# A change to a kernel

A Trainium2 kernel in Tile for eight cores. Each change is traced through the code before it is run; then its result is given, and at the end why.

## The inputs

From the reference program:

~~~python
kernel_name = 'mk_prb_d2_jaxref_r4_8b3d3a'
~~~

The reference program's inputs, by name, type and shape, before any split over the cores:

~~~text
L0_attn_x: bfloat16 [8, 1024, 256]
L0_attn_Wq: bfloat16 [256, 256]
L0_attn_Wk: bfloat16 [256, 256]
L0_attn_Wv: bfloat16 [256, 256]
L0_attn_Wo: bfloat16 [256, 256]
L0_ffn_W_gate: bfloat16 [256, 8]
L0_ffn_b_gate: bfloat16 [8]
L0_ffn_W1: bfloat16 [8, 256, 256]
L0_ffn_b1: bfloat16 [8, 256]
L0_ffn_W2: bfloat16 [8, 256, 256]
L0_ffn_b2: bfloat16 [8, 256]
L1_attn_Wq: bfloat16 [256, 256]
L1_attn_Wk: bfloat16 [256, 256]
L1_attn_Wv: bfloat16 [256, 256]
L1_attn_Wo: bfloat16 [256, 256]
L1_attn_bo: bfloat16 [256]
L1_ffn_We: bfloat16 [8, 256, 256]
L1_ffn_be: bfloat16 [8, 256]
L1_ffn_Wg: bfloat16 [256, 8]
L1_ffn_bg: bfloat16 [8]
~~~

## The kernel

This version passes the check below.

~~~python
from concourse import mybir, bass
AF = mybir.ActivationFunctionType
ALU = mybir.AluOpType
bf = mybir.dt.bfloat16
f32 = mybir.dt.float32
u32 = mybir.dt.uint32
NO_SYNC = mybir.DependencyInfo(mybir.DependencyClass.NoSync, mybir.DependencyReason.DATA)
def input_shard_spec():
    return {"L0_attn_x": (("core_a", "core_b", "hbm"), None, None)}
class K:
    def __init__(self, tc, ins, out):
        self.tc, self.nc, self.ins, self.out = tc, tc.nc, ins, out
    def consts(self):
        nc, cp = self.nc, self.cp
        ident = self.ident = cp.tile([128, 128], bf, name="ident")
        nc.gpsimd.memset(ident[:], 1.0)
        nc.gpsimd.affine_select(ident[:], ident[:], pattern=[[-1, 128]], compare_op=ALU.is_equal, fill=0.0, base=0, channel_multiplier=1)
        par = cp.tile([128, 4], f32, name="par")
        self.even = cp.tile([128, 1], f32, name="even")
        self.odd = cp.tile([128, 1], f32, name="odd")
        nc.gpsimd.memset(par[:], 1.0)
        nc.gpsimd.affine_select(par[:], par[:], pattern=[[-32, 4]], compare_op=ALU.is_ge, fill=0.0, base=0, channel_multiplier=1)
        nc.gpsimd.affine_select(par[:], par[:], pattern=[[32, 4]], compare_op=ALU.is_ge, fill=0.0, base=15, channel_multiplier=-1)
        nc.vector.reduce_sum(self.even[:], par[:], axis=mybir.AxisListType.X)
        nc.vector.tensor_scalar(self.odd[:], self.even[:], -1.0, 1.0, op0=ALU.mult, op1=ALU.add)
        self.mhalf = cp.tile([128, 4], f32, name="mhalf")
        nc.gpsimd.memset(self.mhalf[:], -0.5)
        self.iota = cp.tile([128, 8], f32, name="iota")
        self.V = []
        for l in range(2):
            v = cp.tile([128, 8, 16, 17], bf, name=f"V{l}")
            self.V.append(v)
        nc.gpsimd.memset(self.V[0][:, :, :, 16:17], 1.0)
        self.wpad = []
        for l in range(2):
            w = cp.tile([128, 4, 128], bf, name=f"wpad{l}")
            self.wpad.append(w)
    def load(self):
        nc, cp, ins = self.nc, self.cp, self.ins
        self.x = []
        xv = ins["L0_attn_x"][0].rearrange("(i p) d -> p i d", p=128)
        for g in range(2):
            self.x.append(cp.tile([128, 4, 256], bf, name=f"x{g}"))
        stage = self.stp.tile([128, 32, 256], bf, name="stage")
        self.raw = {}
        def attn_w(l, i, n, eng):
            t = stage[:, 8 * l + 2 * i:8 * l + 2 * i + 2, :]
            eng.dma_start(out=t, in_=ins[f"L{l}_attn_{n}"][:, :].rearrange("(a p) m -> p a m", p=128))
            self.raw[n, l] = t
        nc.sync.dma_start(out=self.x[0][:, 0:2, :], in_=xv[:, 0:2, :])
        nc.scalar.dma_start(out=self.x[0][:, 2:4, :], in_=xv[:, 2:4, :])
        attn_w(0, 0, "Wq", nc.sync)
        attn_w(0, 1, "Wk", nc.scalar)
        attn_w(0, 2, "Wv", nc.sync)
        nc.scalar.dma_start(out=self.x[1][:], in_=xv[:, 4:8, :])
        self.Wg, self.bg = [], []
        self.brow = []
        for l in range(2):
            self.Wg.append(cp.tile([128, 2, 8], bf, name=f"Wg{l}"))
            self.bg.append(cp.tile([128, 8], bf, name=f"bg{l}"))
            self.brow.append(cp.tile([128, 256], bf, name=f"brow{l}"))
        self.b1 = cp.tile([128, 8, 2], bf, name="b1")
        self.b2 = cp.tile([8, 256], bf, name="b2")
        self.W1 = cp.tile([128, 8, 2, 256], bf, name="W1")
        self.W2 = cp.tile([128, 8, 2, 256], bf, name="W2")
        self.We = cp.tile([128, 8, 2, 256], bf, name="We")
        self.bpad = stage[:, 16:24, :].rearrange("p e (a c) -> p e a c", c=128)
        def gate_w(l, wn, bn):
            nc.sync.dma_start(out=self.Wg[l][:], in_=ins[wn][:, :].rearrange("(a p) e -> p a e", p=128))
            nc.sync.dma_start(out=self.bg[l][:], in_=ins[bn][:].partition_broadcast(128))
        def big(t, n):
            v = ins[n][:, :, :].rearrange("e (a p) h -> p e a h", p=128)
            for q in range(4):
                nc.sync.dma_start(out=t[:, 2 * q:2 * q + 2], in_=v[:, 2 * q:2 * q + 2])
        gate_w(0, "L0_ffn_W_gate", "L0_ffn_b_gate")
        big(self.W1, "L0_ffn_W1")
        nc.sync.dma_start(out=self.b1[:], in_=ins["L0_ffn_b1"][:, :].rearrange("e (a p) -> p e a", p=128))
        nc.sync.dma_start(out=self.b2[:], in_=ins["L0_ffn_b2"][:, :])
        attn_w(0, 3, "Wo", nc.sync)
        big(self.W2, "L0_ffn_W2")
        for i, n in enumerate(("Wq", "Wk", "Wv", "Wo")):
            attn_w(1, i, n, nc.sync)
        gate_w(1, "L1_ffn_Wg", "L1_ffn_bg")
        big(self.We, "L1_ffn_We")
    def late_consts(self):
        nc = self.nc
        for l in range(2):
            nc.gpsimd.memset(self.wpad[l][:], 0.0)
            nc.gpsimd.memset(self.wpad[l][:, :, 8:9], 1.0)
            nc.gpsimd.memset(self.brow[l][:], 0.0)
        nc.sync.dma_start(out=self.brow[1][0:8, :], in_=self.ins["L1_ffn_be"][:, :])
        nc.sync.dma_start(out=self.brow[1][8:9, :], in_=self.ins["L1_attn_bo"][:].unsqueeze(0))
        for e in range(8):
            nc.gpsimd.memset(self.iota[:, e:e + 1], float(e))
        nc.gpsimd.memset(self.V[1][:, :, :, 16:17], 1.0)
        nc.gpsimd.memset(self.bpad, 0.0)
        for e in range(8):
            nc.gpsimd.tensor_copy(self.bpad[:, e, :, e:e + 1], self.b1[:, e, :].unsqueeze(2))
        yield 0.0
    def gtile(self, shape, dt, name):
        return self.gp.tile(shape, dt, name=name, tag="g")
    def transpose_weights(self, l, names, evac):
        nc = self.nc
        for n in names:
            raw = self.raw[n, l]
            ps = self.gtile([128, 2, 256], bf, "wT_ps")
            for mb in range(2):
                for nb in range(2):
                    nc.tensor.transpose(ps[:, mb, nb * 128:(nb + 1) * 128], raw[:, nb, mb * 128:(mb + 1) * 128], self.ident[:])
            t = self.cp.tile([128, 2, 256], bf, name=f"{n}T{l}")
            evac(t[:], ps[:])
            self.WT[n, l] = t
            yield 0.4
    def bias_prep(self):
        nc = self.nc
        bp = self.bpad
        self.nb1 = self.cp.tile([128, 8, 2], f32, name="nb1")
        nc.vector.tensor_scalar(self.nb1[:], self.b1[:], -1.0, None, op0=ALU.mult)
        ps = self.gtile([128, 256], f32, "b2ps")
        for e in range(8):
            for hb in range(2):
                nc.tensor.matmul(ps[:], bp[:, e, hb, :], self.W2[:, e, hb, :], start=(e + hb == 0), stop=(e == 7 and hb == 1))
        nc.vector.tensor_tensor(self.brow[0][0:8, :], ps[0:8, :], self.b2[:], op=ALU.add)
        yield 0.9
    def ln_proj(self, l, h):
        nc = self.nc
        g, o = h // 2, 2 * (h % 2)
        first = l == 0 and h == 0
        src = self.x[g] if l == 0 else self.r[0, g]
        st = self.sp.tile([128, 2, 6], f32, name="st")
        mv = self.sp.tile([128, 2, 2], f32, name="mv")
        ve = self.sp.tile([128, 2], f32, name="ve")
        rs = self.sp.tile([128, 2], f32, name="rs")
        xn = self.wp.tile([128, 2, 256], bf, name="xn")
        for i in range(2):
            nc.vector.bn_stats(st[:, i, :], src[:, o + i, :])
            nc.vector.bn_aggr(mv[:, i, :], st[:, i, :])
        nc.vector.tensor_scalar(ve[:], mv[:, :, 1], 1e-5, None, op0=ALU.add)
        nc.gpsimd.tensor_tensor(rs[:], ve[:], self.mhalf[:, 0:2], op=ALU.pow)
        for i in range(2):
            nc.vector.tensor_scalar(xn[:, i, :], src[:, o + i, :], mv[:, i, 0:1], rs[:, i:i + 1], op0=ALU.subtract, op1=ALU.mult)
        yield 0.2
        ps = self.gtile([128, 2, 256], bf, "xT_ps")
        for i in range(2):
            for c in range(2):
                nc.tensor.transpose(ps[:, c, i * 128:(i + 1) * 128], xn[:, i, c * 128:(c + 1) * 128], self.ident[:])
        if h % 2 == 0:
            self.xT[l, g] = self.xp.tile([128, 2, 512], bf, name="xT")
        xT = self.xT[l, g][:, :, o * 128:(o + 2) * 128]
        nc.vector.tensor_copy(xT, ps[:])
        yield 0.3
        for f in range(2):
            fs = slice(f * 128, (f + 1) * 128)
            pqk = self.gtile([128, 2, 256], f32, "pqk")
            for j, n in enumerate(("Wq", "Wk")):
                for mb in range(2):
                    nc.tensor.matmul(pqk[:, j, :], self.WT[n, l][:, mb, fs], xT[:, mb, :], start=(mb == 0), stop=(mb == 1))
            q = self.qp.tile([128, 2, 256], bf, name="q")
            k = self.kp.tile([128, 256], bf, name="k")
            nc.vector.tensor_scalar(q[:, 0, :], pqk[:, 0, :], self.even[:], None, op0=ALU.mult)
            if first:
                nc.scalar.activation(q[:, 1, :], pqk[:, 0, :], AF.Copy, scale=self.odd[:])
            else:
                nc.vector.tensor_scalar(q[:, 1, :], pqk[:, 0, :], self.odd[:], None, op0=ALU.mult)
            nc.vector.tensor_copy(k[:], pqk[:, 1, :])
            self.Q[l, h, f], self.Kt[l, h, f] = q, k
            yield 0.53
        pv = self.gtile([128, 2, 256], f32, "pv")
        for j in range(2):
            for mb in range(2):
                nc.tensor.matmul(pv[:, j, :], xT[:, mb, j * 128:(j + 1) * 128], self.WT["Wv", l][:, mb, :], start=(mb == 0), stop=(mb == 1))
        nc.vector.tensor_copy(self.V[l][:, 2 * h:2 * h + 2, :, 0:16], pv[:].rearrange("p j (h d) -> p j h d", d=16))
        yield 0.53
    def scores(self, slot):
        nc = self.nc
        l, h, f, kb = slot
        q0 = 128 if kb == 2 * h + 1 else 0
        S = [self.Sp.tile([128, 2, 512], f32, name="S")[:, :, 0:2 * (256 - q0)] for _ in range(2)]
        K, Q = self.Kt[l, kb // 2, f], self.Q[l, h, f]
        for r in (2, 3, 0, 1):
            rr = slice(32 * r, 32 * r + 32)
            nc.tensor.matmul(S[r // 2][:, r % 2, :], K[rr, (kb % 2) * 128:(kb % 2 + 1) * 128], Q[rr, :, q0:256],
                             start=True, stop=True, tile_position=(32 * r, 0))
        return S
    def exps(self, slot, S):
        nc = self.nc
        l, h, f, kb = slot
        w = 128 if kb == 2 * h + 1 else 256
        P = []
        for s in range(2):
            p = self.pp.tile([128, 2, 2, w], bf, name="P", tag="P")
            nc.scalar.activation(p[:].rearrange("p r a q -> p r (a q)"), S[s], AF.Exp, scale=0.25)
            if kb >= 2 * h:
                ap = p[:, :, :, 0:128]
                nc.gpsimd.affine_select(ap, ap, pattern=[[0, 2], [0, 2], [1, 128]], compare_op=ALU.is_ge, fill=0.0, base=0, channel_multiplier=-1)
            P.append(p)
        return P
    def pv(self, l, h, f, Ps):
        nc = self.nc
        O = self.gtile([128, 2, 8, 17], f32, "O")
        first, n = True, 0
        for kb in range(2 * h + 2):
            while len(Ps) < min(kb + 2, 2 * h + 2):
                yield None
            P = Ps[kb]
            last = kb == 2 * h + 1
            for qi in ((1,) if last else (0, 1)):
                for hh in range(8):
                    r, par = hh // 2, hh % 2
                    col = 0 if last else 128 * qi
                    nc.tensor.matmul(O[:, qi, hh, :], P[r // 2][:, r % 2, par, col:col + 128], self.V[l][:, kb, 8 * f + hh, :],
                                     start=first, stop=(kb == 2 * h + qi), skip_group_check=True)
                    first = False
            if kb % 2:
                yield 0.8
        la = self.lall[:, l, h, f]
        rl = self.sp.tile([128, 2, 8], f32, name="rl")
        if f == 0:
            self.osb[l, h] = self.op.tile([128, 2, 256], bf, name="osb")
        nc.vector.tensor_scalar(la, O[:, :, :, 16], 1e-12, None, op0=ALU.max)
        nc.vector.reciprocal(rl[:], la)
        nc.vector.tensor_tensor(self.osb[l, h][:, :, f * 128:(f + 1) * 128].rearrange("p q (h d) -> p q h d", d=16),
                                O[:, :, :, 0:16], rl[:].unsqueeze(3).to_broadcast([128, 2, 8, 16]), op=ALU.mult)
    def attention(self):
        slots = [(l, h, f, kb) for l in range(2) for h in range(4) for f in range(2) for kb in range(2 * h + 2)]
        Ps = {}
        while slots[0][:3] not in self.Q:
            self.step()
        S = self.scores(slots[0])
        for n, slot in enumerate(slots):
            self.slot = n
            l, h, f, kb = slot
            u = slot[:3]
            Ps.setdefault(u, []).append(self.exps(slot, S))
            if n + 1 < len(slots):
                nx = slots[n + 1]
                while nx[:3] not in self.Q:
                    self.step()
                S = self.scores(nx)
            if kb == (0 if u == slots[-1][:3] else 2 * h + 1):
                self.pvq.append((u, self.pv(*u, Ps[u])))
            self.fill(self.credit)
        self.slot += 1
        while self.pvq:
            self.pump()
    def gate(self, l, g):
        nc = self.nc
        xT = self.xT[l, g]
        ps = self.gtile([128, 4, 8], f32, "lg_ps")
        for i in range(4):
            for mb in range(2):
                nc.tensor.matmul(ps[:, i, :], xT[:, mb, i * 128:(i + 1) * 128], self.Wg[l][:, mb, :], start=(mb == 0), stop=(mb == 1))
        lg = self.sp.tile([128, 4, 8], f32, name="lg")
        nc.vector.tensor_tensor(lg[:], ps[:], self.bg[l][:].unsqueeze(1).to_broadcast([128, 4, 8]), op=ALU.add)
        mx = self.sp.tile([128, 4, 8], f32, name="mx")
        ix = self.sp.tile([128, 4, 8], u32, name="ix")
        for i in range(4):
            nc.vector.max(mx[:, i, :], lg[:, i, :])
            nc.vector.max_index(ix[:, i, :], mx[:, i, :], lg[:, i, :])
        yield 0.25
        ixf = self.sp.tile([128, 4, 2], f32, name="ixf")
        nc.vector.tensor_copy(ixf[:], ix[:, :, 0:2])
        if l == 0:
            gv = mx
        else:
            gv = self.sp.tile([128, 4, 2], f32, name="gv")
            d = self.sp.tile([128, 4], f32, name="d")
            ed = self.sp.tile([128, 4], f32, name="ed")
            nc.vector.tensor_tensor(d[:], mx[:, :, 1], mx[:, :, 0], op=ALU.subtract)
            nc.scalar.activation(ed[:], d[:], AF.Exp)
            nc.vector.tensor_scalar(d[:], ed[:], 1.0, None, op0=ALU.add)
            nc.vector.reciprocal(gv[:, :, 0], d[:])
            nc.vector.tensor_tensor(gv[:, :, 1], gv[:, :, 0], ed[:], op=ALU.mult)
        wa = self.sp.tile([128, 4, 8], f32, name="wa")
        wb = self.sp.tile([128, 4, 8], f32, name="wb")
        for i in range(4):
            nc.vector.tensor_scalar(wa[:, i, :], self.iota[:], ixf[:, i, 0:1], gv[:, i, 0:1], op0=ALU.is_equal, op1=ALU.mult)
            nc.vector.tensor_scalar(wb[:, i, :], self.iota[:], ixf[:, i, 1:2], gv[:, i, 1:2], op0=ALU.is_equal, op1=ALU.mult)
        yield 0.1
        wpad = self.wpad[l]
        nc.vector.tensor_tensor(wpad[:, :, 0:8], wa[:], wb[:], op=ALU.add)
        pt = self.gtile([128, 4, 128], bf, "wT2_ps")
        for i in range(4):
            nc.tensor.transpose(pt[:, i, :], wpad[:, i, :], self.ident[:])
        wT = self.wp.tile([128, 512], bf, name="wT")
        nc.vector.tensor_copy(wT[:], pt[:].rearrange("p i t -> p (i t)"))
        dr = self.drp.tile([8, 512], bf, name=f"wd{l}{g}")
        nc.sync.dma_start(out=dr[:, :], in_=wT[0:8, :])
        wbc = self.bp.tile([128, 8, 512], bf, name="wbc")
        nc.sync.dma_start(out=wbc[:], in_=dr[:, :].partition_broadcast(128))
        self.wT[l, g], self.wbc[l, g] = wT, wbc
        yield 0.3
    def moe(self, l, g):
        nc = self.nc
        xT, wT, wbc = self.xT[l, g], self.wT[l, g], self.wbc[l, g]
        hs = self.hp.tile([128, 8, 2, 512], bf, name="hs")
        for e in range(8):
            if l == 0:
                for hb in range(2):
                    ph = self.gtile([128, 512], f32, "ph")
                    for mb in range(2):
                        nc.tensor.matmul(ph[:], self.W1[:, e, mb, hb * 128:(hb + 1) * 128], xT[:, mb, :], start=(mb == 0), stop=(mb == 1))
                    nc.vector.scalar_tensor_tensor(hs[:, e, hb, :], ph[:], self.nb1[:, e, hb:hb + 1], wbc[:, e, :], op0=ALU.max, op1=ALU.mult)
                    yield 0.53
            else:
                nc.vector.tensor_tensor(hs[:, e], xT[:], wbc[:, e, :].unsqueeze(1).to_broadcast([128, 2, 512]), op=ALU.mult)
                yield 0.1
        W = self.W2 if l == 0 else self.We
        src = self.x[g] if l == 0 else self.r[0, g]
        r = self.rp.tile([128, 4, 256], f32, name="r")
        for i in range(4):
            ts = slice(i * 128, (i + 1) * 128)
            py = self.gtile([128, 256], f32, "py")
            nc.tensor.matmul(py[:], wT[:, ts], self.brow[l][:], start=True, stop=False)
            for e in range(8):
                for hb in range(2):
                    nc.tensor.matmul(py[:], hs[:, e, hb, ts], W[:, e, hb, :], start=False, stop=(e == 7 and hb == 1))
                if e % 2:
                    yield 0.55
            nc.vector.tensor_tensor(r[:, i, :], py[:], src[:, i, :], op=ALU.add)
        self.r[l, g] = r
    def fin(self, l, h):
        nc = self.nc
        g, o = h // 2, 2 * (h % 2)
        osb, r = self.osb[l, h], self.r[l, g]
        pt = self.gtile([128, 2, 2, 128], bf, "oT_ps")
        for c in range(2):
            for j in range(2):
                nc.tensor.transpose(pt[:, j, c, :], osb[:, j, c * 128:(c + 1) * 128], self.ident[:])
        oT = self.wp.tile([128, 2, 2, 128], bf, name="oT")
        nc.vector.tensor_copy(oT[:], pt[:])
        yield 0.3
        po = self.gtile([128, 2, 256], f32, "po")
        for j in range(2):
            for c in range(2):
                nc.tensor.matmul(po[:, j, :], oT[:, j, c, :], self.WT["Wo", l][:, c, :], start=(c == 0), stop=(c == 1))
        if l == 0:
            dst = r[:, o:o + 2, :]
        else:
            self.ob[h] = self.obp.tile([128, 2, 256], bf, name="ob")
            dst = self.ob[h][:]
        nc.vector.tensor_tensor(dst, po[:], r[:, o:o + 2, :], op=ALU.add)
        yield 0.3
        if l == 1:
            self.share(h)
            yield 0.1
    def share(self, h):
        tc, nc = self.tc, self.nc
        ev = self.ep.tile([128, 8, 2, 256], bf, name="ev")
        with tc.collective(replica_groups=[list(range(8))], shared_outs=[ev[:]], sems=1) as cc:
            inc = cc.remote_dma_broadcast_einops(ev[:], self.ob[h][:], remote_sem=cc.sems[0], repeat="R p i d -> S p R i d")
            cc.wait_inc(cc.sems[0], inc, acquire=[ev[:]])
        for i in range(2):
            t = 256 * h + 128 * i
            (nc.sync, nc.scalar)[i].dma_start(out=self.out[:, t:t + 128, :].rearrange("r p d -> p r d"), in_=ev[:, :, i, :])
    def add(self, name, gen):
        self.queue.append((name, gen))
    def step(self):
        while self.queue:
            name, gen = self.queue[0]
            c = next(gen, None)
            if c is not None:
                return c
            print("filler", name, "done at", self.slot)
            self.queue.pop(0)
    def pump(self):
        while self.pvq:
            key, gen = self.pvq[0]
            self.need(f"p{key[0]}{key[1]}")
            c = next(gen, -1)
            if c != -1:
                return c
            self.pvq.pop(0)
            if key[2] == 1:
                self.done(*key[:2])
    def fill(self, cost):
        self.bank = min(self.bank + cost, 1.5 * cost)
        while self.bank > 0:
            a = self.step()
            b = self.pump()
            if a is None and b is None:
                break
            self.bank -= (a or 0) + (b or 0)
    def need(self, name):
        if any(n == name for n, _ in self.queue): print("FORCED", name, self.slot, [n for n, _ in self.queue])
        while any(n == name for n, _ in self.queue):
            self.step()
    def run(self):
        from contextlib import ExitStack
        tc, nc = self.tc, self.nc
        with ExitStack() as es:
            pool = lambda n, b: es.enter_context(tc.sbuf_pool(name=n, bufs=b))
            self.cp, self.sp, self.wp = pool("const", 1), pool("small", 2), pool("work", 2)
            self.xp, self.qp, self.kp = pool("xT", 3), pool("q", 6), pool("k", 12)
            self.pp, self.op = pool("P", 26), pool("osb", 3)
            self.bp, self.hp, self.rp = pool("wbc", 1), pool("hs", 1), pool("r", 3)
            self.stp = pool("stage", 1)
            self.ep, self.obp = pool("ev", 2), pool("ob", 2)
            self.drp = es.enter_context(tc.tile_pool(name="dr", bufs=1, space=bass.MemoryType.DRAM))
            self.Sp = es.enter_context(tc.psum_pool(name="S", bufs=3))
            self.gp = es.enter_context(tc.psum_pool(name="g", bufs=2))
            self.WT, self.xT, self.Q, self.Kt = {}, {}, {}, {}
            self.osb, self.wT, self.wbc, self.r, self.ob = {}, {}, {}, {}, {}
            self.queue, self.pvq, self.bank, self.credit, self.slot = [], [], 0.0, 1.4, 0
            self.load()
            self.consts()
            self.lall = self.cp.tile([128, 2, 4, 2, 2, 8], f32, name="lall")
            with tc.manual_schedule(engines={mybir.EngineType.PE}):
                self.main()
    def done(self, l, h):
        ve = lambda o, i: self.nc.vector.tensor_copy(o, i)
        if (l, h) == (0, 0):
            self.add("f00", self.fin(0, 0))
        elif (l, h) == (0, 1):
            self.add("f01", self.fin(0, 1))
            self.add("wT1", self.transpose_weights(1, ("Wq", "Wk", "Wv", "Wo"), ve))
            self.add("p10", self.ln_proj(1, 0))
            self.add("p11", self.ln_proj(1, 1))
            self.add("g01", self.gate(0, 1))
            self.add("m01", self.moe(0, 1))
        elif (l, h) == (0, 2):
            self.add("f02", self.fin(0, 2))
            self.add("p12", self.ln_proj(1, 2))
        elif (l, h) == (0, 3):
            self.add("f03", self.fin(0, 3))
            self.add("p13", self.ln_proj(1, 3))
            self.add("g10", self.gate(1, 0))
            self.add("m10", self.moe(1, 0))
        elif (l, h) == (1, 0):
            self.add("f10", self.fin(1, 0))
        elif (l, h) == (1, 1):
            self.add("f11", self.fin(1, 1))
            self.add("g11", self.gate(1, 1))
            self.add("m11", self.moe(1, 1))
        else:
            self.add(f"f1{h}", self.fin(1, h))
    def main(self):
        nc = self.nc
        ve = lambda o, i: nc.vector.tensor_copy(o, i)
        self.add("wT", self.transpose_weights(0, ("Wq", "Wk", "Wv"), lambda o, i: nc.scalar.copy(o, i)))
        self.add("p00", self.ln_proj(0, 0))
        self.add("p01", self.ln_proj(0, 1))
        self.add("late", self.late_consts())
        self.add("wTo", self.transpose_weights(0, ("Wo",), ve))
        self.add("p02", self.ln_proj(0, 2))
        self.add("g00", self.gate(0, 0))
        self.add("p03", self.ln_proj(0, 3))
        self.add("bias", self.bias_prep())
        self.add("m00", self.moe(0, 0))
        self.attention()
        self.need("f13")
def kernel(tc, ins, outs):
    K(tc, ins, outs[0]).run()
~~~

## The check

Each version is built for the chip and then run in the instruction-level simulator with its race detector on. The run must end, and the outputs must be finite and agree with the reference within bounds. A version can fail by a data race, a semaphore race, a deadlock, NaN or inf, wrong values, a read of memory that it has not written, or a refusal by the build. The simulator fills memory that was never written with NaN and refuses most reads of bytes that still belong to an earlier tile. Tile gives a tile its slot at its first write; tiles of one tag take their slots in the order in which the code first writes them, while other ready work may be reordered; a deadlock over slots is found when the kernel is built.

## Change 1, to the kernel above

~~~diff
--- before.py
+++ after.py
@@ -170,6 +170,7 @@
             for mb in range(2):
                 nc.tensor.matmul(pv[:, j, :], xT[:, mb, j * 128:(j + 1) * 128], self.WT["Wv", l][:, mb, :], start=(mb == 0), stop=(mb == 1))
         nc.vector.tensor_copy(self.V[l][:, 2 * h:2 * h + 2, :, 0:16], pv[:].rearrange("p j (h d) -> p j h d", d=16))
+        self.Vdone.add((l, h))
         yield 0.53
     def scores(self, slot):
         nc = self.nc
@@ -211,8 +212,8 @@
                     nc.tensor.matmul(O[:, qi, hh, :], P[r // 2][:, r % 2, par, col:col + 128], self.V[l][:, kb, 8 * f + hh, :],
                                      start=first, stop=(kb == 2 * h + qi), skip_group_check=True)
                     first = False
-            if kb % 2:
-                yield 0.8
+            if kb % 4 == 3 or last:
+                yield 0.4 * (kb % 4) + 0.2
         la = self.lall[:, l, h, f]
         rl = self.sp.tile([128, 2, 8], f32, name="rl")
         if f == 0:
@@ -224,8 +225,7 @@
     def attention(self):
         slots = [(l, h, f, kb) for l in range(2) for h in range(4) for f in range(2) for kb in range(2 * h + 2)]
         Ps = {}
-        while slots[0][:3] not in self.Q:
-            self.step()
+        self.need(lambda: slots[0][:3] in self.Q)
         S = self.scores(slots[0])
         for n, slot in enumerate(slots):
             self.slot = n
@@ -234,12 +234,11 @@
             Ps.setdefault(u, []).append(self.exps(slot, S))
             if n + 1 < len(slots):
                 nx = slots[n + 1]
-                while nx[:3] not in self.Q:
-                    self.step()
+                self.need(lambda: nx[:3] in self.Q)
                 S = self.scores(nx)
             if kb == (0 if u == slots[-1][:3] else 2 * h + 1):
                 self.pvq.append((u, self.pv(*u, Ps[u])))
-            self.fill(self.credit)
+            self.fill(1.5 if n < 50 else 1.25)
         self.slot += 1
         while self.pvq:
             self.pump()
@@ -271,14 +270,13 @@
             nc.vector.tensor_scalar(d[:], ed[:], 1.0, None, op0=ALU.add)
             nc.vector.reciprocal(gv[:, :, 0], d[:])
             nc.vector.tensor_tensor(gv[:, :, 1], gv[:, :, 0], ed[:], op=ALU.mult)
-        wa = self.sp.tile([128, 4, 8], f32, name="wa")
-        wb = self.sp.tile([128, 4, 8], f32, name="wb")
-        for i in range(4):
-            nc.vector.tensor_scalar(wa[:, i, :], self.iota[:], ixf[:, i, 0:1], gv[:, i, 0:1], op0=ALU.is_equal, op1=ALU.mult)
-            nc.vector.tensor_scalar(wb[:, i, :], self.iota[:], ixf[:, i, 1:2], gv[:, i, 1:2], op0=ALU.is_equal, op1=ALU.mult)
+        oh = self.sp.tile([128, 4, 2, 8], f32, name="oh")
+        nc.vector.tensor_tensor(oh[:], self.iota[:].unsqueeze(1).unsqueeze(1).to_broadcast([128, 4, 2, 8]),
+                                ixf[:].unsqueeze(3).to_broadcast([128, 4, 2, 8]), op=ALU.is_equal)
+        nc.vector.tensor_tensor(oh[:], oh[:], gv[:, :, 0:2].unsqueeze(3).to_broadcast([128, 4, 2, 8]), op=ALU.mult)
+        wpad = self.wpad[l]
+        nc.vector.tensor_tensor(wpad[:, :, 0:8], oh[:, :, 0, :], oh[:, :, 1, :], op=ALU.add)
         yield 0.1
-        wpad = self.wpad[l]
-        nc.vector.tensor_tensor(wpad[:, :, 0:8], wa[:], wb[:], op=ALU.add)
         pt = self.gtile([128, 4, 128], bf, "wT2_ps")
         for i in range(4):
             nc.tensor.transpose(pt[:, i, :], wpad[:, i, :], self.ident[:])
@@ -292,6 +290,8 @@
         yield 0.3
     def moe(self, l, g):
         nc = self.nc
+        while (l, g) not in self.wbc:
+            yield None
         xT, wT, wbc = self.xT[l, g], self.wT[l, g], self.wbc[l, g]
         hs = self.hp.tile([128, 8, 2, 512], bf, name="hs")
         for e in range(8):
@@ -322,6 +322,8 @@
     def fin(self, l, h):
         nc = self.nc
         g, o = h // 2, 2 * (h % 2)
+        while (l, g) not in self.r:
+            yield None
         osb, r = self.osb[l, h], self.r[l, g]
         pt = self.gtile([128, 2, 2, 128], bf, "oT_ps")
         for c in range(2):
@@ -343,6 +345,7 @@
         yield 0.3
         if l == 1:
             self.share(h)
+            self.shared.add(h)
             yield 0.1
     def share(self, h):
         tc, nc = self.tc, self.nc
@@ -353,20 +356,21 @@
         for i in range(2):
             t = 256 * h + 128 * i
             (nc.sync, nc.scalar)[i].dma_start(out=self.out[:, t:t + 128, :].rearrange("r p d -> p r d"), in_=ev[:, :, i, :])
-    def add(self, name, gen):
-        self.queue.append((name, gen))
-    def step(self):
-        while self.queue:
-            name, gen = self.queue[0]
-            c = next(gen, None)
-            if c is not None:
+    def add(self, name, gen, bulk=False):
+        self.queues[bulk].append((name, gen))
+    def step(self, bulk):
+        q = self.queues[bulk]
+        while q:
+            name, gen = q[0]
+            c = next(gen, -1)
+            if c != -1:
                 return c
             print("filler", name, "done at", self.slot)
-            self.queue.pop(0)
+            q.pop(0)
     def pump(self):
         while self.pvq:
             key, gen = self.pvq[0]
-            self.need(f"p{key[0]}{key[1]}")
+            self.need(lambda: (key[0], key[1]) in self.Vdone)
             c = next(gen, -1)
             if c != -1:
                 return c
@@ -376,15 +380,18 @@
     def fill(self, cost):
         self.bank = min(self.bank + cost, 1.5 * cost)
         while self.bank > 0:
-            a = self.step()
-            b = self.pump()
-            if a is None and b is None:
+            c = [self.pump()]
+            for bulk in (False, True):
+                if self.bank > sum(x or 0 for x in c):
+                    c.append(self.step(bulk))
+            if not any(x is not None for x in c):
                 break
-            self.bank -= (a or 0) + (b or 0)
-    def need(self, name):
-        if any(n == name for n, _ in self.queue): print("FORCED", name, self.slot, [n for n, _ in self.queue])
-        while any(n == name for n, _ in self.queue):
-            self.step()
+            self.bank -= sum(x or 0 for x in c)
+    def need(self, ready):
+        if not ready(): print("FORCED", self.slot, [n for n, _ in self.queues[0]], [n for n, _ in self.queues[1]])
+        while not ready():
+            if self.step(False) is None and self.step(True) is None:
+                raise RuntimeError("nothing left to trace")
     def run(self):
         from contextlib import ExitStack
         tc, nc = self.tc, self.nc
@@ -393,47 +400,27 @@
             self.cp, self.sp, self.wp = pool("const", 1), pool("small", 2), pool("work", 2)
             self.xp, self.qp, self.kp = pool("xT", 3), pool("q", 6), pool("k", 12)
             self.pp, self.op = pool("P", 26), pool("osb", 3)
-            self.bp, self.hp, self.rp = pool("wbc", 1), pool("hs", 1), pool("r", 3)
+            self.bp, self.hp, self.rp = pool("wbc", 2), pool("hs", 1), pool("r", 3)
             self.stp = pool("stage", 1)
             self.ep, self.obp = pool("ev", 2), pool("ob", 2)
             self.drp = es.enter_context(tc.tile_pool(name="dr", bufs=1, space=bass.MemoryType.DRAM))
             self.Sp = es.enter_context(tc.psum_pool(name="S", bufs=3))
             self.gp = es.enter_context(tc.psum_pool(name="g", bufs=2))
             self.WT, self.xT, self.Q, self.Kt = {}, {}, {}, {}
+            self.Vdone, self.shared = set(), set()
             self.osb, self.wT, self.wbc, self.r, self.ob = {}, {}, {}, {}, {}
-            self.queue, self.pvq, self.bank, self.credit, self.slot = [], [], 0.0, 1.4, 0
+            self.queues, self.pvq, self.bank, self.credit, self.slot = ([], []), [], 0.0, 1.5, 0
             self.load()
             self.consts()
             self.lall = self.cp.tile([128, 2, 4, 2, 2, 8], f32, name="lall")
             with tc.manual_schedule(engines={mybir.EngineType.PE}):
                 self.main()
     def done(self, l, h):
-        ve = lambda o, i: self.nc.vector.tensor_copy(o, i)
-        if (l, h) == (0, 0):
-            self.add("f00", self.fin(0, 0))
-        elif (l, h) == (0, 1):
-            self.add("f01", self.fin(0, 1))
-            self.add("wT1", self.transpose_weights(1, ("Wq", "Wk", "Wv", "Wo"), ve))
-            self.add("p10", self.ln_proj(1, 0))
-            self.add("p11", self.ln_proj(1, 1))
-            self.add("g01", self.gate(0, 1))
-            self.add("m01", self.moe(0, 1))
-        elif (l, h) == (0, 2):
-            self.add("f02", self.fin(0, 2))
-            self.add("p12", self.ln_proj(1, 2))
-        elif (l, h) == (0, 3):
-            self.add("f03", self.fin(0, 3))
-            self.add("p13", self.ln_proj(1, 3))
-            self.add("g10", self.gate(1, 0))
-            self.add("m10", self.moe(1, 0))
-        elif (l, h) == (1, 0):
-            self.add("f10", self.fin(1, 0))
-        elif (l, h) == (1, 1):
-            self.add("f11", self.fin(1, 1))
-            self.add("g11", self.gate(1, 1))
-            self.add("m11", self.moe(1, 1))
-        else:
-            self.add(f"f1{h}", self.fin(1, h))
+        self.add(f"f{l}{h}", self.fin(l, h))
+        if l == 0:
+            self.add(f"p1{h}", self.ln_proj(1, h))
+            if h % 2:
+                self.add(f"g1{h // 2}", self.gate(1, h // 2))
     def main(self):
         nc = self.nc
         ve = lambda o, i: nc.vector.tensor_copy(o, i)
@@ -441,13 +428,18 @@
         self.add("p00", self.ln_proj(0, 0))
         self.add("p01", self.ln_proj(0, 1))
         self.add("late", self.late_consts())
-        self.add("wTo", self.transpose_weights(0, ("Wo",), ve))
         self.add("p02", self.ln_proj(0, 2))
+        self.add("p03", self.ln_proj(0, 3))
         self.add("g00", self.gate(0, 0))
-        self.add("p03", self.ln_proj(0, 3))
-        self.add("bias", self.bias_prep())
-        self.add("m00", self.moe(0, 0))
+        self.add("g01", self.gate(0, 1))
+        self.add("wTo", self.transpose_weights(0, ("Wo",), ve), bulk=True)
+        self.add("bias", self.bias_prep(), bulk=True)
+        self.add("m00", self.moe(0, 0), bulk=True)
+        self.add("wT1", self.transpose_weights(1, ("Wq", "Wk", "Wv", "Wo"), ve), bulk=True)
+        self.add("m01", self.moe(0, 1), bulk=True)
+        self.add("m10", self.moe(1, 0), bulk=True)
+        self.add("m11", self.moe(1, 1), bulk=True)
         self.attention()
-        self.need("f13")
+        self.need(lambda: 3 in self.shared)
 def kernel(tc, ins, outs):
     K(tc, ins, outs[0]).run()
~~~

### Trace

1. Hunks in diff order.
- `ln_proj`: `self.Vdone.add((l, h))` is bookkeeping only.
- `pv`: yields move to `kb % 4 == 3 or last`, so `O` (PSUM tag "g") is open at other points.
- `attention`: `need` takes a predicate; the credit becomes 1.5, then 1.25.
- `gate`: `wa`, `wb` [128,4,8] f32 become `oh` [128,4,2,8] f32.
- `moe`, `fin`: they yield None until `wbc` or `r` exists. `fin` also records `shared`.
- `add`, `step`, `pump`, `fill`, `need`: two queues, small and bulk.
- `run`: pool "wbc" goes from 1 to 2 buffers.
- `done`, `main`: a new order of generators.

2. `Vdone` and `shared` are created in `run` before `self.main()`. `queues` is the pair `([], [])`, indexed by the boolean. `key` and `nx` are read by lambdas called at once. The names close.

3. `oh`: the first `tensor_tensor` reads `iota` broadcast to [128,4,2,8] and `ixf` [128,4,2] broadcast on the last dim, and writes fp32 in SBUF. The second multiplies by `gv[:, :, 0:2]` in place over identical addresses. For l=0 `gv = mx` with 8 columns, and the slice takes two. `wpad[:, :, 0:8]` gets the sum of `oh[:, :, 0, :]` and `oh[:, :, 1, :]`, the same arithmetic as before. All operands start at partition 0, so the Vector-engine hang between inputs in different quadrants, which the Trainium skill describes, cannot arise here. `iota` and `wpad` are set by "late", which precedes g00. Closed.

4. Do three generators exhaust tag "g", which has two PSUM slots? Only `O` and `py` stay open across yields; `xT_ps`, `pqk`, `ph`, `pt` and `po` are evacuated before their yields. PE order is fixed, so `O` and `py` both mid-sum plus a small-queue tile would be a cycle. `O` is mid-sum at a yield only for h=2,3 after kb=3, and in the last unit. For h=0 and h=1 the yield follows the last matmul, and the DVE evacuation needs no later matmul once it has an `osb` slot.

5. Where is `py` mid-sum while the small queue can move? m00 needs g00, then spends 16 trips of 0.53 before its first `py`; the small queue by then has only g01 left and then stands at f00, which needs `r[0,0]`. m01 comes after four wT1 steps and 16 more trips, against 17 small steps (f00 2, p10 5, f01 2, p11 5, g10 3), after which f02 blocks. m10 has only eight 0.1 trips, so p13 and g11 do overlap its `py`. The costs put this near slots 47–55, where the pv units are h=1 of layer 1, appended at 47 and 51; the first h=2 unit is appended at 57. During m11's `py`, f12 stands blocked on `r[1,1]`. No crossing is found, though the exact slots are estimates.

6. Weights before use: p10 reads `WT["Wq",1]`. f00 unblocks only when m00 ends, and that same `step(True)` goes on to wT1 and makes Wq. Before `pqk`, four small steps pass (f00 twice, p10 twice). `fill` gives bulk a turn whenever bank exceeds the sum, so Wk is expected in time; Wv has two more trips. The `need` loop favours the small queue, but m00 ends near slot 25, long before slot 40 needs `Q[1,0,0]`. Likely closed.

7. Other rings. `osb` has 3: (1,1) needs f02's transposes, and m01 ends near slot 46, just before that unit's evacuation. If m01 is a little late, `py` still cycles through the other g slot, so it can finish. `wT` and `wbc` have 2: g10 follows m00 and g11 follows m01. `r` has 3: the fourth follows m10's reads of `r[0,0]`. `k` has 12: p12 comes after layer 0's scores. These are orderly.

8. Space: "wbc" is [128,8,512] bf16, 8192 B, now held twice. Bytes per partition, small tiles rounded to 32 B.
- const: ident 256; par, even, odd, mhalf, iota 160; V 2×4352 = 8704; wpad 2048; x 4096; Wg and bg 128; brow 1024; b1 32; b2 512; W1, W2, We 24576; nb1 64; eight transposed weights 8192; lall 1024. Sum 50816.
- stage 32×256×2 = 16384. Running 67200.
- xT 3×2048 = 6144; q 6×1024 = 6144; k 12×512 = 6144. Running 85632.
- P 26×2048 = 53248 (the slot is the largest P). Running 138880.
- osb 3072; wbc 2×8192 = 16384; hs 16384. Running 174720.
- r 3×4096 = 12288; ev 2×8192 = 16384; ob 2048. Running 205440.
- work: xn, wT, oT, each 2×1024, 6144. Running 211584.
- small, per buffer: st 64, mv, ve, rs 96, rl 64, lg, mx, ix 384, ixf, gv, d, ed 128, oh 256 = 992; twice 1984. Total 213568.

9. The limit: the Trainium skill's SBUF page gives 224 KiB active less 16 KiB descriptor scratch, about 208 KiB, which is 212992 B. The total is 576 B over. Could rounding be the whole excess? Without rounding, const falls by 120 (par 16, even 4, odd 4, mhalf 16, bg 16 each) and small by 224, giving 213224, still 232 B over.

10. Before the change: one `wbc` less, and `wa` plus `wb` at 256 equal `oh` at 256, so 213568 − 8192 = 205376, which fits with 7616 spare. That agrees with the passing code. The second `wbc` needs 8192, more than the 7616 spare. All these pools stay open together in one `ExitStack`, so nothing is reclaimed, and the P ring is left at 26.

11. Weighing: the space overrun holds on every schedule and is met at build; the slot cycle of step 4 is only possible, and the estimates keep it apart. The margin is small and the page's 208 KiB is approximate, so a slightly larger usable size would let it build, after which the new order appears sound. The forecast is a refusal for lack of SBUF space, caused by `pool("wbc", 2)`.

Verdict before the run: the build refuses it (chance of passing: 35 in 100).

### Result

The version was refused by the build.

~~~text
ValueError: Not enough space for pool "ob" with 2 kb per partition, max_allocated=0 in MemoryType.SB. There was 1.28125 kb per partition left
Pool allocated at kernel.py:444
~~~

## Trying a fix

Steps 8 to 10 found it: the second `wbc` buffer's 8192 B. Pool "ob", placed last, asks 2 kb; 1.28125 kb, or 1312 B, remain, so 736 B are missing. One `ob` buffer is 1024 B and fits, sparing `wbc` and P.

~~~diff
--- before.py
+++ after.py
@@ -114,4 +114,6 @@
     def bias_prep(self):
         nc = self.nc
+        while any(n == "late" for n, _ in self.queues[0]):
+            yield None
         bp = self.bpad
         self.nb1 = self.cp.tile([128, 8, 2], f32, name="nb1")
@@ -403,5 +405,5 @@
             self.bp, self.hp, self.rp = pool("wbc", 2), pool("hs", 1), pool("r", 3)
             self.stp = pool("stage", 1)
-            self.ep, self.obp = pool("ev", 2), pool("ob", 2)
+            self.ep, self.obp = pool("ev", 2), pool("ob", 1)
             self.drp = es.enter_context(tc.tile_pool(name="dr", bufs=1, space=bass.MemoryType.DRAM))
             self.Sp = es.enter_context(tc.psum_pool(name="S", bufs=3))
~~~

The pool leaves 288 B; `share` of one h must only finish reading `ob` before the next write. A hidden fault is met too: in slot 0's second `fill` trip the bulk queue would trace `bias_prep` before "late" writes `bpad` and clears `brow[0]`. The added wait orders them, and the small queue never needs the bulk queue to reach "late". The slot estimates of steps 5 to 7 remain the main risk. Chance of passing: 72 in 100.

The patched version passed the check.

The run confirms that both hunks together pass; neither was tested alone, and the patched version was not run on a chip. The patch cures the refusal and keeps both `wbc` buffers and all 26 P buffers. It gives up one thing: the `ob` write of one `fin` may no longer overlap the previous send's read. The guard orders "bias" behind "late" and nothing more.

## Why change 1 failed

The deciding rule is the builder's space check: pools open together in one `ExitStack` must fit side by side, and the pool named is only the first that no longer fits, here the last SBUF pool opened. Before the change a single `wbc` buffer left 7456 B spare after "ob", less than one more such buffer.

The second fault, seen by recounting the code and not by a run, has its own rule. Tile takes dependencies from the order in which the code traces accesses. A read traced before its write gets no edge from it, and a `memset` traced after a result erases it. The single queue had kept "late" ahead of "bias"; two queues do not.

On a chip. The build refuses this version, so no program exists and nothing reaches a chip.

The trace in hindsight. The forecast was right. Steps 8 to 10 decided it by adding up every pool; the sum of 213568 B recounts correctly.

Step 9's "The total is 576 B over" is 160 B short of the 736 B that the message gives, and step 10's "7616 spare" becomes 7456 B. Both rest on taking 208 KiB as exact, which step 11 itself called approximate. The tiles before "ob" sum to 211520 B, so the message implies about 212832 B usable; no printed line explains the difference.

The slot cycle of step 4 and the slot estimates in steps 5 to 7 rest on guessed timing. The patched version keeps the same `pv` yields and two "g" slots and passed, so no cycle arose there. Its guard on "bias" delays the bulk queue a little, so the pass does not confirm the exact slots.

Step 11's "the new order appears sound" overlooked `bias_prep`. In the `fill` of slot 0 the second bulk turn (bank 0.57 against 0.53) goes to "bias", while "late" still stands behind p01 in the small queue. `bias_prep` would then read `bpad` before `late_consts` writes it, and the later memset of `brow[0]` would erase its result. The refusal came first, so no run showed this fault; the patched version closes it by making "bias" wait for "late".

To carry over. When a change raises `bufs` of a large SBUF pool in a kernel near the limit, add up all pools open together in bytes and compare the growth with the spare, leaving a few hundred bytes of doubt around the skill's approximate 208 KiB. When it also splits one queue of generators in two, check each pair that relied on the old order.
